# Attention phase: the order in which queries, keys, values and head spreading for coming images run on the tensor, scalar and GpSimd engines, with the waits on the shared projection bank

A Trainium2 kernel in raw Bass, reviewed for correctness before it was run.

## The reference

~~~python
import numpy as np
import jax
import jax.numpy as jnp
def _softmax(x, axis=-1):
    return jax.nn.softmax(x, axis=axis)
def _gelu(x):
    return jax.nn.gelu(x, approximate=True)
def _silu(x):
    return jax.nn.silu(x)
def _sigmoid(x):
    return jax.nn.sigmoid(x)
def _layernorm(x, axis=-1, eps=1e-05):
    m = jnp.mean(x, axis=axis, keepdims=True)
    v = jnp.var(x, axis=axis, keepdims=True)
    return (x - m) / jnp.sqrt(v + eps)
def _scatter_add(tgt, idx, src, axis=0):
    return tgt.at[idx].add(src)
def _segment_sum(src, seg, n):
    return jax.ops.segment_sum(src, seg, n)
kernel_name = 'mk_vit_tower_d1_tok_img512_r4_a7b2cb'
def setup_inputs(seed: int=0):
    np.random.seed(seed)
    _w = jnp.asarray
    def _rec_inputs():
        import jax
        import jax.numpy as jnp
        _rk = jax.random.key(seed)
        x = -0.000190493 + 0.999948 * jax.random.normal(jax.random.fold_in(_rk, 1), (64, 2, 104, 104), jnp.float32)
        return x
    x = _rec_inputs()
    def _L0_tok_setup():
        import jax, jax.numpy as jnp
        import numpy as np
        HP = 4
        PATCH = 8
        EPS = 1e-07
        def _shifts(x):
            h, w = (x.shape[2], x.shape[3])
            pad2 = ((0, 0), (0, 0))
            left_up = jnp.pad(x[:, :, HP:, :w - HP], pad2 + ((0, HP), (HP, 0)))
            right_up = jnp.pad(x[:, :, HP:, HP:], pad2 + ((0, HP), (0, HP)))
            left_down = jnp.pad(x[:, :, :h - HP, :w - HP], pad2 + ((HP, 0), (HP, 0)))
            right_down = jnp.pad(x[:, :, :h - HP, HP:], pad2 + ((HP, 0), (0, HP)))
            return (left_up, right_up, left_down, right_down)
        key = jax.random.key(seed)
        k1, k2, k3, k4 = jax.random.split(key, 4)
        B, C, S = (128, 2, 104)
        embed_dim = 128
        x = jax.random.normal(k1, (B, C, S, S), dtype=jnp.float32)
        gamma = 1.0 + 0.05 * jax.random.normal(k2, (10, S, S), dtype=jnp.float32)
        beta = 0.05 * jax.random.normal(k3, (10, S, S), dtype=jnp.float32)
        W = 0.02 * jax.random.normal(k4, (embed_dim, 10, PATCH, PATCH), dtype=jnp.float32)
        b = jnp.zeros((embed_dim,), dtype=jnp.float32)
        return {'x': x, 'gamma': gamma, 'beta': beta, 'W': W, 'b': b}
    _L0_tok_all = _L0_tok_setup()
    _L0_tok_in = {k: v for k, v in _L0_tok_all.items() if k in ('gamma', 'beta', 'W', 'b')}
    del _L0_tok_all
    def _L0_attn_setup():
        import jax, jax.numpy as jnp
        import numpy as np
        B, S, D = (2, 512, 128)
        H = 8
        G = 4
        LAMBDA_INIT = 0.2
        EPS = 1e-05
        key = jax.random.key(seed)
        ks = jax.random.split(key, 16)
        n = jax.random.normal
        return {'x': n(ks[0], (B, S, D), jnp.float32), 'K1_w': n(ks[1], (D, D), jnp.float32) * 0.02, 'K1_b': n(ks[2], (D,), jnp.float32) * 0.02, 'Q1_w': n(ks[3], (D, D), jnp.float32) * 0.02, 'K2_w': n(ks[4], (D, D), jnp.float32) * 0.02, 'K2_b': n(ks[5], (D,), jnp.float32) * 0.02, 'Q2_w': n(ks[6], (D, D), jnp.float32) * 0.02, 'V_w': n(ks[7], (D, D), jnp.float32) * 0.02, 'lambda_q1': n(ks[8], (H, 1), jnp.float32), 'lambda_k1': n(ks[9], (H, 1), jnp.float32), 'lambda_q2': n(ks[10], (H, 1), jnp.float32), 'lambda_k2': n(ks[11], (H, 1), jnp.float32), 'gn_w': jnp.ones((D,), jnp.float32), 'gn_b': jnp.zeros((D,), jnp.float32), 'out_w': n(ks[12], (D, D), jnp.float32) * 0.02, 'out_b': n(ks[13], (D,), jnp.float32) * 0.02}
    _L0_attn_all = _L0_attn_setup()
    _L0_attn_in = {k: v for k, v in _L0_attn_all.items() if k in ('K1_w', 'K1_b', 'Q1_w', 'K2_w', 'K2_b', 'Q2_w', 'V_w', 'lambda_q1', 'lambda_k1', 'lambda_q2', 'lambda_k2', 'gn_w', 'gn_b', 'out_w', 'out_b')}
    del _L0_attn_all
    def _L0_ffn_setup():
        import jax, jax.numpy as jnp
        import numpy as np
        K = 2
        key = jax.random.key(seed)
        k1, k2, k3, k4 = jax.random.split(key, 4)
        B, L, D, H, E = (8, 256, 128, 256, 16)
        x = jax.random.normal(k1, (B, L, D), dtype=jnp.float32)
        W_gate = jax.random.normal(k2, (D, E), dtype=jnp.float32) * 0.02
        W1 = jax.random.normal(k3, (E, D, H), dtype=jnp.float32) * 0.02
        W2 = jax.random.normal(k4, (E, H, D), dtype=jnp.float32) * 0.02
        return {'x': x, 'W_gate': W_gate, 'W1': W1, 'W2': W2}
    _L0_ffn_all = _L0_ffn_setup()
    _L0_ffn_in = {k: v for k, v in _L0_ffn_all.items() if k in ('W_gate', 'W1', 'W2')}
    del _L0_ffn_all
    return {'x': x, 'L0_tok_gamma': _L0_tok_in['gamma'], 'L0_tok_beta': _L0_tok_in['beta'], 'L0_tok_W': _L0_tok_in['W'], 'L0_tok_b': _L0_tok_in['b'], 'L0_attn_K1_w': _L0_attn_in['K1_w'], 'L0_attn_K1_b': _L0_attn_in['K1_b'], 'L0_attn_Q1_w': _L0_attn_in['Q1_w'], 'L0_attn_K2_w': _L0_attn_in['K2_w'], 'L0_attn_K2_b': _L0_attn_in['K2_b'], 'L0_attn_Q2_w': _L0_attn_in['Q2_w'], 'L0_attn_V_w': _L0_attn_in['V_w'], 'L0_attn_lambda_q1': _L0_attn_in['lambda_q1'], 'L0_attn_lambda_k1': _L0_attn_in['lambda_k1'], 'L0_attn_lambda_q2': _L0_attn_in['lambda_q2'], 'L0_attn_lambda_k2': _L0_attn_in['lambda_k2'], 'L0_attn_gn_w': _L0_attn_in['gn_w'], 'L0_attn_gn_b': _L0_attn_in['gn_b'], 'L0_attn_out_w': _L0_attn_in['out_w'], 'L0_attn_out_b': _L0_attn_in['out_b'], 'L0_ffn_W_gate': _L0_ffn_in['W_gate'], 'L0_ffn_W1': _L0_ffn_in['W1'], 'L0_ffn_W2': _L0_ffn_in['W2']}
def reference(x, L0_tok_gamma, L0_tok_beta, L0_tok_W, L0_tok_b, L0_attn_K1_w, L0_attn_K1_b, L0_attn_Q1_w, L0_attn_K2_w, L0_attn_K2_b, L0_attn_Q2_w, L0_attn_V_w, L0_attn_lambda_q1, L0_attn_lambda_k1, L0_attn_lambda_q2, L0_attn_lambda_k2, L0_attn_gn_w, L0_attn_gn_b, L0_attn_out_w, L0_attn_out_b, L0_ffn_W_gate, L0_ffn_W1, L0_ffn_W2):
    import jax
    import jax.numpy as jnp
    def _L0_tok_ref(x, gamma, beta, W, b):
        import jax, jax.numpy as jnp
        import numpy as np
        HP = 4
        PATCH = 8
        EPS = 1e-07
        def _shifts(x):
            h, w = (x.shape[2], x.shape[3])
            pad2 = ((0, 0), (0, 0))
            left_up = jnp.pad(x[:, :, HP:, :w - HP], pad2 + ((0, HP), (HP, 0)))
            right_up = jnp.pad(x[:, :, HP:, HP:], pad2 + ((0, HP), (0, HP)))
            left_down = jnp.pad(x[:, :, :h - HP, :w - HP], pad2 + ((HP, 0), (HP, 0)))
            right_down = jnp.pad(x[:, :, :h - HP, HP:], pad2 + ((HP, 0), (0, HP)))
            return (left_up, right_up, left_down, right_down)
        lu, ru, ld, rd = _shifts(x)
        concat = jnp.concatenate((x, lu, ru, ld, rd), axis=1)
        mean = jnp.mean(concat, axis=(1, 2, 3), keepdims=True)
        var = jnp.var(concat, axis=(1, 2, 3), keepdims=True)
        normed = (concat - mean) * jax.lax.rsqrt(var + EPS)
        normed = normed * gamma[None] + beta[None]
        y = jax.lax.conv_general_dilated(normed, W, window_strides=(PATCH, PATCH), padding='VALID', dimension_numbers=('NCHW', 'OIHW', 'NCHW'))
        y = y + b[None, :, None, None]
        B, E = (y.shape[0], y.shape[1])
        y = y.reshape(B, E, -1).transpose(0, 2, 1)
        return y
    def _L0_attn_ref(x, K1_w, K1_b, Q1_w, K2_w, K2_b, Q2_w, V_w, lambda_q1, lambda_k1, lambda_q2, lambda_k2, gn_w, gn_b, out_w, out_b):
        import jax, jax.numpy as jnp
        import numpy as np
        B, S, D = (2, 512, 128)
        H = 8
        G = 4
        LAMBDA_INIT = 0.2
        EPS = 1e-05
        b, s, d = x.shape
        hd = d // H
        def heads(t):
            return t.reshape(b, s, H, hd).transpose(0, 2, 1, 3)
        q1 = heads(x @ Q1_w.T)
        k1 = heads(x @ K1_w.T + K1_b)
        q2 = heads(x @ Q2_w.T)
        k2 = heads(x @ K2_w.T + K2_b)
        v = heads(x @ V_w.T)
        scale = hd ** 0.5
        a1 = jax.nn.softmax(jnp.einsum('bhqd,bhkd->bhqk', q1, k1) / scale, axis=-1)
        a2 = jax.nn.softmax(jnp.einsum('bhqd,bhkd->bhqk', q2, k2) / scale, axis=-1)
        lam = jnp.exp(lambda_q1 * lambda_k1) - jnp.exp(lambda_q2 * lambda_k2) + LAMBDA_INIT
        attn = a1 - lam.reshape(1, H, 1, 1) * a2
        o = jnp.einsum('bhqk,bhkd->bhqd', attn, v)
        o = o.transpose(0, 2, 1, 3).reshape(b, s, d)
        xc = o.transpose(0, 2, 1).reshape(b, G, d // G, s)
        mu = xc.mean(axis=(2, 3), keepdims=True)
        var = xc.var(axis=(2, 3), keepdims=True)
        xn = ((xc - mu) * jax.lax.rsqrt(var + EPS)).reshape(b, d, s)
        xn = xn * gn_w[None, :, None] + gn_b[None, :, None]
        y = xn.transpose(0, 2, 1) @ out_w.T + out_b
        return y
    def _L0_ffn_ref(x, W_gate, W1, W2):
        import jax, jax.numpy as jnp
        import numpy as np
        K = 2
        B, L, D = x.shape
        E = W_gate.shape[1]
        xf = x.reshape(-1, D)
        T = xf.shape[0]
        probs = jax.nn.softmax(xf @ W_gate, axis=-1)
        top_g, top_i = jax.lax.top_k(probs, K)
        gates = jnp.zeros((T, E), dtype=x.dtype).at[jnp.arange(T)[:, None], top_i].set(top_g)
        def step(y, params):
            W1e, W2e, ge = params
            h = jax.nn.gelu(xf @ W1e, approximate=False)
            return (y + ge[:, None] * (h @ W2e), None)
        y0 = jnp.zeros((T, D), dtype=x.dtype)
        y, _ = jax.lax.scan(step, y0, (W1, W2, gates.T))
        return y.reshape(B, L, D)
    h = _L0_tok_ref(x, L0_tok_gamma, L0_tok_beta, L0_tok_W, L0_tok_b)
    h = h + _L0_attn_ref(_layernorm(h, axis=-1), L0_attn_K1_w, L0_attn_K1_b, L0_attn_Q1_w, L0_attn_K2_w, L0_attn_K2_b, L0_attn_Q2_w, L0_attn_V_w, L0_attn_lambda_q1, L0_attn_lambda_k1, L0_attn_lambda_q2, L0_attn_lambda_k2, L0_attn_gn_w, L0_attn_gn_b, L0_attn_out_w, L0_attn_out_b)
    h = h + _L0_ffn_ref(_layernorm(h, axis=-1), L0_ffn_W_gate, L0_ffn_W1, L0_ffn_W2)
    return h
_drawn_inputs = setup_inputs
def setup_inputs(seed=0):
    import zlib
    import numpy as np
    out = dict(_drawn_inputs(seed))
    spreads = {'L0_tok_b': (0.0, 0.1), 'L0_attn_gn_w': (1.0, 0.2), 'L0_attn_gn_b': (0.0, 0.1)}
    factors = {'L0_attn_K1_w': 3.548,
     'L0_attn_K1_b': 8.0,
     'L0_attn_Q1_w': 3.614,
     'L0_attn_K2_w': 4.668,
     'L0_attn_K2_b': 8.0,
     'L0_attn_Q2_w': 4.569,
     'L0_ffn_W_gate': 7.171,
     'L0_ffn_W1': 6.777,
     'L0_ffn_W2': 6.561}
    for name, (base, spread) in spreads.items():
        noise = np.random.default_rng([zlib.crc32(name.encode()), seed]).standard_normal(out[name].shape)
        drawn = base * np.exp(spread * noise) if base else spread * noise
        out[name] = jnp.asarray(drawn.astype(out[name].dtype))
    for name, factor in factors.items():
        out[name] = (out[name] * factor).astype(out[name].dtype)
    return out
~~~

## The kernel before

This version passed the check below.

Parts that the change does not touch are left out, as marked.

~~~python
import concourse.bass as bass
from concourse import mybir
from concourse.bass import ds
from contextlib import ExitStack
F32 = mybir.dt.float32
BF16 = mybir.dt.bfloat16
U32 = mybir.dt.uint32
I32 = mybir.dt.int32
ALU = mybir.AluOpType
ACT = mybir.ActivationFunctionType
AX = mybir.AxisListType
B, C, S = 64, 2, 104
PATCH, HALF = 8, 4
NP = S // PATCH
NT = NP * NP
ND = NP + 1
V = 5
D = 128
GB = 8
NG = B // GB
GT = GB * NT
TT = 104
TPG = GT // TT
NTILES = NG * TPG
TOKENS = B * NT
IMG = PATCH * S
DPAD = IMG + S + IMG + HALF
def wait_value(eng, sem, value, met):
    if met is not None and not isinstance(value, int):
        value = eng.snap(eng.to_reg(value))
        eng.wait_ge(met, 1)
    eng.wait_ge(sem, value)
def wait_count(eng, sem, per, b, n, met=None):
    value = per * b + n
    if isinstance(value, int) and value <= 0:
        return
    wait_value(eng, sem, value, met)
# ... lines 38 to 54 left out
def sb_of(nc, ctx, prefix):
    return lambda name, shape, dt=F32: ctx.enter_context(nc.sbuf_tensor(f"{prefix}_{name}", shape, dt))
def ps_of(nc, ctx, prefix):
    return lambda name, shape, dt=F32: ctx.enter_context(nc.psum_tensor(f"{prefix}_{name}", shape, dt))
def sem_of(nc, ctx, prefix):
    return lambda name: ctx.enter_context(nc.semaphore(f"{prefix}_{name}"))
def token_phase(nc, x, gamma, beta, tok_w, tok_b, edge_masks, ident, hid, xt):
    ctx = ExitStack()
    with ctx:
# ... lines 64 to 125 left out
        FILLS = 8
        XFILLS = 4
        PIX_LINKS = 6
        GD = 6
        GP = GB - GD
# ... lines 131 to 139 left out
        def _(sp):
# ... lines 141 to 146 left out
            def load(g, i, u):
                if isinstance(g, int) and g < 2:
                    sp.wait_ge(s_init, 1)
                wait_count(sp, s_cols, 2, g - 2, 2)
                img = x[ds(g * GB, GB)] if not isinstance(g, int) else x[g * GB:(g + 1) * GB]
                for c in range(C):
                    sp.dma_start(raw_p[u][:, c, :], img[:, c].rearrange("b (p i) w -> b p (i w)", i=PATCH))\
# ... lines 154 to 165 left out
        LOADS = 16 * C * 4
        @block.gpsimd
        def _(pool):
# ... lines 169 to 202 left out
            def body(g, i, u):
                left = NG if not isinstance(g, int) else NG - g
                times_gamma(g, u)
                if left > 2:
                    order(g + 2, i + 1, u)
                if left > 1:
                    image_power(g + 1)
                token_power(g)
# ... lines 211 to 220 left out
        def _(pe):
            pe.wait_ge(s_const, 96)
            pe.wait_ge(s_init, 1)
            def turn(g):
                for f, (kind, q0, n) in enumerate(fills()):
                    if f in (0, 4):
                        wait_count(pe, s_cols, 2, g, 1 + f // 4)
                    wait_count(pe, s_tpe, FILLS, g, f - 3)
                    cols, rows = (cols_p, GB * NP) if kind == "p" else (cols_d, GB * ND)
                    for q in range(n):
                        ins = pe.transpose(tp[f % 4][:, q, 0:rows],
# ... lines 232 to 256 left out
            def body(g, i, u):
                left = NG if not isinstance(g, int) else NG - g
                past = not (isinstance(g, int) and g == 0)
                for k in range(XFILLS - 1):
                    embed(g, k)
                    if past:
                        turn_normed(g - 1, k)
                if past:
                    turn_normed(g - 1, XFILLS - 1)
                if left > 2:
                    turn(g + 2)
                embed(g, XFILLS - 1)
                if left > 1:
                    stats(g + 1)
            for v in range(V):
# ... lines 272 to 287 left out
        def _(act):
            act.wait_ge(s_const, 96)
            def evict(g, u):
                wait_count(act, s_gam, GD, g - 2, GD)
                wait_count(act, s_gamp, GP, g - 2, GP)
                for f, (kind, q0, n) in enumerate(fills()):
                    wait_count(act, s_tp, FILLS, g, f + 1)
                    src = tp[f % 4]
                    if kind == "p":
                        ins = act.activation(pat[u][:, :, :, q0:q0 + n].rearrange("p b a q -> p q (b a)"),
                                             src[:, 0:n, 0:GB * NP], ACT.Copy)
                    else:
                        out = dia[u][:, :, :, :].rearrange("p b a q -> p q a b")
                        src = src[:, :, 0:GB * ND].rearrange("p q (a b) -> p q a b", b=GB)
                        lo, hi = q0, q0 + n
                        if lo == 0:
                            act.activation(out[:, 0], src[:, 0], ACT.Copy, scale=masks[:, 0:1])
                            lo = 1
                        if hi == ND:
                            act.activation(out[:, NP], src[:, NP - q0], ACT.Copy, scale=masks[:, 1:2])
                            hi = NP
                        ins = act.activation(out[:, lo:hi], src[:, lo - q0:hi - q0], ACT.Copy)
                    ins.then_inc(s_tpe, 1)
            def normalise(g, u):
                wait_count(act, s_shift, 1, g, 1)
                for b in range(GB):
                    for buf in (pat[u], dia[u]):
                        ins = act.activation(buf[:, b, :, :], buf[:, b, :, :], ACT.Identity,
                                             bias=shift[:, b:b + 1], scale=rstd[:, b:b + 1])
                    ins.then_inc(s_norm, 1)
            def normalise_tokens(g):
                wait_count(act, s_tshift, 1, g, 1)
                for k in range(XFILLS + 1):
                    if k < XFILLS:
                        for t in range(4 * k, min(4 * k + 4, TPG)):
                            ins = act.activation(xl[k % 2][:, t - 4 * k, :],
                                                 hid[:, ds(g * TPG + t, 1), :].rearrange("p o d -> p (o d)"),
                                                 ACT.Identity, bias=tshift[:, t:t + 1], scale=trstd[:, t:t + 1])
                        ins.then_inc(s_xl, 1)
                    if k > 0:
# ... lines 328 to 331 left out
            def body(g, i, u):
                left = NG if not isinstance(g, int) else NG - g
                if not (isinstance(g, int) and g == 0):
                    normalise_tokens(g - 1)
                if left > 2:
                    evict(g + 2, u)
                if left > 1:
                    normalise(g + 1, 1 - u)
            evict(0, 0)
# ... lines 341 to 345 left out
        def _(dve):
# ... lines 347 to 401 left out
            def body(g, i, u):
                more = not (isinstance(g, int) and g + 1 >= NG)
                pix = Chain(dve, s_pix, PIX_LINKS, g + 1)
                times_gamma(g, u, range(2))
                if not (isinstance(g, int) and g == 0):
                    token_shift(g - 1)
                times_gamma(g, u, range(2, GD))
                put(g, 0)
                if more:
                    pixel_stats(g + 1, 1 - u, range(GB // 2))
                put(g, 1)
                if more:
                    pixel_sums(pixel_stats(g + 1, 1 - u, range(GB // 2, GB)), pix.link)
                put(g, 2)
                if more:
                    pixel_var(g + 1, pix.link)
                    pix.end()
                put(g, 3)
                put(g, 4)
                if more:
                    pixel_shift(g + 1)
                put(g, 5)
# ... lines 424 to 438 left out
H = 8
HD = D // H
HP = H // 2
A = 2
KA, KB = 128, NT - 128
KBP = 64
ODD = KA + KBP
TAILS = ((0, 2, 4), (1, 3, 5), (6, 7))
SLOTS = H + len(TAILS)
UNIT = 3
STEPS = -(-SLOTS // UNIT)
FLIPS = -(-SLOTS // 2)
PVS = HP + 1
def slots_of(j):
    return range(UNIT * j, min(UNIT * j + UNIT, SLOTS))
def attention_phase(nc, proj_w, k_bias, head_mask, lam_in, ident, xt):
    ctx = ExitStack()
    with ctx:
# ... lines 457 to 469 left out
        rcp = sb("rcp", [128, A, SLOTS])
        prob = sb("prob", [128, STEPS, A, UNIT, NT])
        att = sb("att", [128, FLIPS, ODD + NT])
        flip = sb("flip", [128, FLIPS, 3, 128])
        va = [sb(f"va{u}", [128, HP, 2, 2 * HD]) for u in range(2)]
        vb = [sb(f"vb{u}", [128, HP, 2 * HD]) for u in range(2)]
        vc = [sb(f"vc{u}", [128, 96]) for u in range(2)]
        bx = ps("bx", [128, 512])
        bs = [ps(f"bs{i}", [128, 512]) for i in range(4)]
        bt = [ps(f"bt{i}", [128, 512]) for i in range(2)]
        bo = ps("bo", [128, 512])
        s_const = sem("const")
        s_zero = sem("zero")
        s_lam = sem("lam")
        s_xc = sem("xc")
        s_q, s_qe = sem("q"), sem("qe")
        s_k, s_ke = sem("k"), sem("ke")
        s_kt = sem("kt")
        s_v, s_ve = sem("v"), sem("ve")
        s_qm = sem("qm")
        s_s = sem("s")
        s_mx = sem("mx")
        s_p = sem("p")
        s_rcp = sem("rcp")
        s_sc = sem("sc")
        s_comb = sem("comb")
        s_t, s_te = sem("t"), sem("te")
        s_pv = sem("pv")
        s_o = sem("o")
        s_dve = sem("dve")
        UNITS = A * STEPS
        LINKS = STEPS
        block = ctx.enter_context(nc.Block())
        @block.sync
        def _(sp):
            for dst, src in ((w[:, :, :], proj_w), (kbias[:, :], k_bias), (hmask[:, :], head_mask),
                             (lam4[:, :, :], lam_in)):
                sp.dma_start(dst, src).then_inc(s_const, 16)
        CONST = 16 * 4
        @block.gpsimd
        def _(pool):
            for u in range(2):
                for t in (xc[u][:, NT:], qm[u][:, :, H:, :], va[u][:, :, :, :], vb[u][:, :, :], vc[u][:, :]):
                    pool.memset(t, 0.0)
            ins = pool.memset(att[:, :, :], 0.0)
            ins.then_inc(s_zero, 1)
            pool.wait_ge(s_zero, 1)
            pool.wait_ge(s_const, CONST)
            def fetch(b, u):
                wait_count(pool, s_v, 1, b - 2, 1, met=s_const)
                pool.tensor_copy(xc[u][:, 0:NT], xt[:, ds(b * NT, NT)]).then_inc(s_xc, 1)
            def spread(b, u, a, part):
                if a == 0 and part == 0:
                    wait_count(pool, s_qe, 1, b, 1)
                    wait_count(pool, s_s, UNITS, b - 2, UNITS)
                hs = slice(part * HP, (part + 1) * HP)
                ins = pool.tensor_tensor(qm[u][:, a, hs, :], qf[u][:, a, 0:KA].unsqueeze(1).broadcast_to([128, HP, KA]),
                                         hmask[:, hs].unsqueeze(2).broadcast_to([128, HP, KA]), ALU.mult)
                if part == 1:
                    for i, heads in enumerate(TAILS):
                        n, hs = len(heads), slice(heads[0], heads[-1] + 1, heads[1] - heads[0])
                        ins = pool.tensor_tensor(
                            qm[u][:, a, H + i, 0:n * KB].rearrange("p (h n) -> p h n", n=KB),
                            qf[u][:, a, KA:NT].unsqueeze(1).broadcast_to([128, n, KB]),
                            hmask[:, hs].unsqueeze(2).broadcast_to([128, n, KB]), ALU.mult)
                if a == A - 1 and part == 1:
                    ins.then_inc(s_qm, 1)
            def scale(b, j):
                wait_count(pool, s_rcp, STEPS, b, j + 1)
                m = len(slots_of(j))
                tiles = prob[:, j, 1, 0:m, :]
                pool.tensor_tensor(tiles, tiles, rcp[:, 1, UNIT * j:UNIT * j + m].unsqueeze(2).broadcast_to([128, m, NT]),
                                   ALU.mult).then_inc(s_sc, 1)
            def wrap(b, u):
                wait_count(pool, s_ke, 1, b, 1, met=s_const)
                pool.tensor_copy(kf[u][:, :, 0:KB], kf[u][:, :, NT:]).then_inc(s_kt, 1)
            def body(b, i, u):
                more = not (isinstance(b, int) and b + 2 >= B)
                scale(b, 0)
                if more:
                    fetch(b + 2, u)
                for j in range(1, STEPS):
                    scale(b, j)
                    if more and j > 1:
                        spread(b + 2, u, 0, j - 2)
                if more:
                    spread(b + 2, u, 1, 0)
                    spread(b + 2, u, 1, 1)
                    wrap(b + 2, u)
            for b in range(2):
                fetch(b, b)
            for b in range(2):
                for a in range(A):
                    for part in range(2):
                        spread(b, b, a, part)
                wrap(b, b)
            rounds(pool, B, 2, 2, body)
        @block.tensor
        def _(pe):
            pe.wait_ge(s_const, CONST)
            pe.wait_ge(s_zero, 1)
            def queries(b, u):
                wait_count(pe, s_xc, 1, b, 1)
                wait_count(pe, s_ve, 1, b - 1, 1)
                for a in range(A):
                    ins = pe.matmul(bx[:, a * NT:(a + 1) * NT], w[:, a, :], xc[u][:, 0:NT], start=True, stop=True)
                ins.then_inc(s_q, 1)
            def keys(b, u):
                wait_count(pe, s_qe, 1, b, 1)
                for a in range(A):
                    ins = pe.matmul(bx[:, a * NT:(a + 1) * NT], w[:, 2 + a, :], xc[u][:, 0:NT], start=True, stop=True)
                ins.then_inc(s_k, 1)
            def values(b, u):
                wait_count(pe, s_ke, 1, b, 1)
                pe.matmul(bx[:, 0:D], xc[u][:, 0:KA], w[:, 4, :], start=True, stop=True)
                pe.matmul(bx[0:KBP, D:2 * D], xc[u][:, KA:], w[:, 4, :], start=True, stop=True)
                pe.matmul(bx[KBP:, D:2 * D], xc[u][:, KA:], w[:, 4, :], start=True, stop=True).then_inc(s_v, 1)
            def score(b, u, j):
                if j == 0:
                    wait_count(pe, s_qm, 1, b, 1)
                    wait_count(pe, s_kt, 1, b, 1)
                for a in range(A):
                    n = A * j + a
                    wait_count(pe, s_p, UNITS, b, n - 3)
                    for s, t in enumerate(slots_of(j)):
                        k0 = 0 if t % 2 else KB
                        ins = pe.matmul(bs[n % 4][:, s * NT:(s + 1) * NT], qm[u][:, a, t, :], kf[u][:, a, k0:k0 + NT],
                                        start=True, stop=True)
                    ins.then_inc(s_s, 1)
            def turn(b, j):
                done = min(SLOTS, UNIT * (j + 1))
                for k in range(FLIPS):
                    if not UNIT * j < min(2 * k + 2, SLOTS) <= done:
                        continue
                    wait_count(pe, s_comb, STEPS, b, j + 1)
                    wait_count(pe, s_te, FLIPS, b, k - 1)
                    for c, col in enumerate((0, KA, ODD + KB)[:3 if 2 * k + 1 < SLOTS else 2]):
                        ins = pe.transpose(bt[k % 2][:, c * 128:(c + 1) * 128], att[:, k, col:col + 128], ident[0][:, :])
                    ins.then_inc(s_t, 1)
            def weigh(b, u, g):
                wait_count(pe, s_te, FLIPS, b, g + 1 if g < HP else FLIPS)
                if g == 0:
                    wait_count(pe, s_ve, 1, b, 1)
                    wait_count(pe, s_o, 1, b - 1, 1)
                if g < HP:
                    out = bo[32 * g:32 * g + 32, 0:KA]
                    for o in range(2):
                        pe.matmul(out, va[u][:, g, o, :], flip[:, g, 2 * o, :], start=o == 0, stop=False)
                    ins = pe.matmul(out, vb[u][:, g, :], flip[:, g, 1, :], start=False, stop=True)
                else:
                    for g in range(HP):
                        out = bo[32 * g:32 * g + 32, KA:NT]
                        for o in range(2):
                            i = next(i for i, heads in enumerate(TAILS) if 2 * g + o in heads)
                            at = KB * TAILS[i].index(2 * g + o)
                            pe.matmul(out, va[u][:, g, o, :], flip[:, HP + i // 2, 2 * (i % 2), at:at + KB],
                                      start=o == 0, stop=False)
                        if g < HP - 1:
                            ins = pe.matmul(out, vb[u][:, g, :], flip[:, HP, 1, KB * g:KB * g + KB], start=False, stop=True)
                        else:
                            for o in range(2):
                                ins = pe.matmul(out, vc[u][:, 32 * o:32 * o + 32], flip[:, HP + 1, 1, KB * o:KB * o + KB],
                                                start=False, stop=o == 1)
                ins.then_inc(s_pv, 1)
            def body(b, i, u):
                left = B if not isinstance(b, int) else B - b
                past = not (isinstance(b, int) and b == 0)
                score(b, u, 2)
                if past:
                    turn(b - 1, 3)
                    weigh(b - 1, 1 - u, 3)
                if left > 1:
                    values(b + 1, 1 - u)
                score(b, u, 3)
                turn(b, 0)
                if past:
                    weigh(b - 1, 1 - u, HP)
                if left > 1:
                    score(b + 1, 1 - u, 0)
                if left > 2:
                    queries(b + 2, u)
                turn(b, 1)
                weigh(b, u, 0)
                if left > 1:
                    score(b + 1, 1 - u, 1)
                if left > 2:
                    keys(b + 2, u)
                turn(b, 2)
                weigh(b, u, 1)
                weigh(b, u, 2)
            queries(0, 0)
            keys(0, 0)
            values(0, 0)
            queries(1, 1)
            keys(1, 1)
            score(0, 0, 0)
            score(0, 0, 1)
            rounds(pe, B, 2, 2, body)
            turn(B - 1, 3)
            weigh(B - 1, 1, 3)
            weigh(B - 1, 1, HP)
        @block.scalar
        def _(act):
            act.wait_ge(s_const, CONST)
            act.wait_ge(s_zero, 1)
            def queries(b, u):
                wait_count(act, s_q, 1, b, 1)
                wait_count(act, s_qm, 1, b - 2, 1)
                act.activation(qf[u][:, :, :], bx[:, 0:A * NT].rearrange("p (a n) -> p a n", a=A), ACT.Copy,
                               scale=HD ** -0.5).then_inc(s_qe, 1)
            def keys(b, u):
                wait_count(act, s_k, 1, b, 1)
                wait_count(act, s_s, UNITS, b - 2, UNITS)
                for a in range(A):
                    ins = act.activation(kf[u][:, a, KB:], bx[:, a * NT:(a + 1) * NT], ACT.Identity,
                                         bias=kbias[:, a:a + 1])
                ins.then_inc(s_ke, 1)
            def values(b, u):
                wait_count(act, s_v, 1, b, 1)
                wait_count(act, s_pv, PVS, b - 2, PVS)
                v = bx[:, 0:2 * D].rearrange("p (t g o d) -> p t g o d", t=2, g=HP, o=2)
                act.activation(va[u][:, :, 0, 0:HD], v[:, 0, :, 0, :], ACT.Copy)
                act.activation(va[u][:, :, 1, HD:], v[:, 0, :, 1, :], ACT.Copy)
                act.activation(vb[u][0:KBP, :, 0:HD], v[0:KBP, 1, :, 0, :], ACT.Copy)
                act.activation(vc[u][0:KBP, :].rearrange("p (o c) -> p o c", o=2)[:, :, 0:HD], v[0:KBP, 1, HP - 1, :, :],
                               ACT.Copy)
                act.activation(vb[u][KBP:, :, HD:], v[KBP:, 1, :, 1, :], ACT.Copy).then_inc(s_ve, 1)
            def exps(b, j):
                wait_count(act, s_comb, STEPS, b - 1, j + 1)
                for a in range(A):
                    n = A * j + a
                    wait_count(act, s_mx, UNITS, b, n + 1)
                    for s, t in enumerate(slots_of(j)):
                        ins = act.activation(prob[:, j, a, s, :], bs[n % 4][:, s * NT:(s + 1) * NT], ACT.Exp,
                                             bias=nmax[:, a, t:t + 1], accum_out=rsum[:, a, t:t + 1])
                    ins.then_inc(s_p, 1)
            def body(b, i, u):
                left = B if not isinstance(b, int) else B - b
                exps(b, 1)
                exps(b, 2)
                if left > 1:
                    values(b + 1, 1 - u)
                exps(b, 3)
                if left > 2:
                    queries(b + 2, u)
                if left > 1:
                    exps(b + 1, 0)
                if left > 2:
                    keys(b + 2, u)
            act.wait_ge(s_lam, 1)
            act.activation(lw[:, :, :], lw[:, :, :], ACT.Exp).then_inc(s_lam, 1)
            queries(0, 0)
            keys(0, 0)
            values(0, 0)
            queries(1, 1)
            keys(1, 1)
            exps(0, 0)
            rounds(act, B, 2, 2, body)
        @block.vector
        def _(dve):
            dve.wait_ge(s_zero, 1)
            dve.wait_ge(s_const, CONST)
            dve.tensor_tensor(lw[:, :, :], lam4[:, 0:2, :], lam4[:, 2:4, :], ALU.mult).then_inc(s_lam, 1)
            dve.wait_ge(s_lam, 2)
            dve.tensor_tensor(nlam[:, :], lw[:, 1, :], lw[:, 0, :], ALU.subtract).then_inc(s_lam, 1)
            dve.wait_ge(s_lam, 3)
            dve.tensor_scalar(nlam[:, :], nlam[:, :], -0.2, None, ALU.add).then_inc(s_lam, 1)
            dve.wait_ge(s_lam, 4)
            def reduce(b, j):
                m = len(slots_of(j))
                for a in range(A):
                    n = A * j + a
                    wait_count(dve, s_s, UNITS, b, n + 1)
                    dve.tensor_reduce(nmax[:, a, UNIT * j:UNIT * j + m],
                                      bs[n % 4][:, 0:m * NT].rearrange("p (s n) -> p s n", n=NT),
                                      AX.X, ALU.max, negate=True).then_inc(s_mx, 1)
            def factors(b, j, chain):
                cols = slice(UNIT * j, UNIT * j + len(slots_of(j)))
                wait_count(dve, s_p, UNITS, b, A * (j + 1))
                chain.link(dve.reciprocal(rcp[:, :, cols], rsum[:, :, cols]))
                dve.tensor_tensor(rcp[:, 1, cols], rcp[:, 1, cols], nlam[:, cols], ALU.mult).then_inc(s_rcp, 1)
            def combine(b, j):
                wait_count(dve, s_sc, STEPS, b, j + 1)
                wait_count(dve, s_t, FLIPS, b - 1, slots_of(j)[-1] // 2 + 1)
                for s, t in enumerate(slots_of(j)):
                    at = ODD * (t % 2)
                    ins = dve.scalar_tensor_tensor(out=att[:, t // 2, at:at + NT], in0=prob[:, j, 0, s, :],
                                                   scalar=rcp[:, 0, t:t + 1], in1=prob[:, j, 1, s, :],
                                                   op0=ALU.mult, op1=ALU.add)
                ins.then_inc(s_comb, 1)
            def evict(b, ks):
                for k in ks:
                    wait_count(dve, s_t, FLIPS, b, k + 1)
                    wait_count(dve, s_pv, PVS, b - 1, min(k, HP) + 1)
                    n = 3 * 128 if 2 * k + 1 < SLOTS else 2 * 128
                    dve.tensor_copy(flip[:, k, :, :].rearrange("p c q -> p (c q)")[:, 0:n], bt[k % 2][:, 0:n]).then_inc(s_te, 1)
            def put(b):
                wait_count(dve, s_pv, PVS, b, PVS)
                dve.tensor_copy(xt[:, ds(b * NT, NT)], bo[:, 0:NT]).then_inc(s_o, 1)
            def body(b, i, u):
                more = not (isinstance(b, int) and b + 1 >= B)
                chain = Chain(dve, s_dve, LINKS, b)
                past = not (isinstance(b, int) and b == 0)
                for j, done in enumerate(((4, 5), (0,), (1, 2), (3,))):
                    factors(b, j, chain)
                    if j + 2 < STEPS:
                        reduce(b, j + 2)
                    elif more:
                        reduce(b + 1, j + 2 - STEPS)
                    if j > 0:
                        evict(b, done)
                    elif past:
                        evict(b - 1, done)
                    combine(b, j)
                    if j == 1 and past:
                        put(b - 1)
                chain.end()
            reduce(0, 0)
            reduce(0, 1)
            rounds(dve, B, 2, 2, body)
            evict(B - 1, (4, 5))
            put(B - 1)
E = 16
K = 2
F = 256
ROW = D + 1
PT = 128
CAP = TOKENS + PT
MTILES = (K * TOKENS + E * (PT - 1)) // PT
XROWS = E * CAP + PT
NOWHERE = 1 << 20
def routing_phase(nc, gn, group_mean, out_w, out_b, gate_w, iotas, prefix, w12, ident, hid, xt, gates, table,
                  weights, xd):
    ctx = ExitStack()
    with ctx:
# ... lines 805 to 822 left out
        rstd = sb("rstd", [128, GB])
        scale = sb("scale", [128, GB])
        shift = sb("shift", [128, GB])
        xn = [sb(f"xn{u}", [128, GB, NT]) for u in range(2)]
# ... lines 827 to 849 left out
        skip = sb("skip", [1, E])
        past = sb("past", [1, MTILES, E])
        tab = sb("tab", [1, MTILES])
        padrow = sb("padrow", [1, E], I32)
# ... lines 854 to 889 left out
        PROJ_LINKS, GATE_LINKS = 11, 13 + TPG
        XF = 4
# ... lines 892 to 906 left out
        CONST = 160
        @block.gpsimd
        def _(pool):
# ... lines 910 to 928 left out
            def body(g, i, u):
                more = not (isinstance(g, int) and g + 1 >= NG)
                past = not (isinstance(g, int) and g == 0)
                if past:
                    send(g - 1, 1 - u, range(0, 4))
                token_power(g)
                if past:
                    send(g - 1, 1 - u, range(4, 8))
                if more:
                    image_power(g + 1)
                if past:
                    send(g - 1, 1 - u, range(8, TPG))
            image_power(0)
# ... lines 942 to 946 left out
        def _(pe):
# ... lines 948 to 981 left out
            def body(g, i, u):
                more = not (isinstance(g, int) and g + 1 >= NG)
                turn(g, u)
                logits(g)
                if more:
                    stats(g + 1)
                count(g)
                if more:
                    project(g + 1, 1 - u, range(XF))
            stats(0)
# ... lines 992 to 994 left out
        def _(act):
            act.wait_ge(s_const, CONST)
            def normalise(g, u):
                wait_count(act, s_shift, 1, g, 1)
                wait_count(act, s_cy, XF, g - 2, XF)
                for b in range(GB):
                    act.activation(xn[u][:, b, :], xt[:, ds((g * GB + b) * NT, NT)], ACT.Identity,
                                   bias=shift[:, b:b + 1], scale=scale[:, b:b + 1]).then_inc(s_xn, 1)
            def body(g, i, u):
                wait_count(act, s_lg, 1, g - 1, 1)
# ... lines 1005 to 1009 left out
                act.activation(prob[:, :, :], logit[:, :, :], ACT.Exp).then_inc(s_exp, 1)
                if not (isinstance(g, int) and g + 1 >= NG):
                    normalise(g + 1, 1 - u)
                for k in range(XF):
# ... lines 1014 to 1019 left out
        def _(dve):
# ... lines 1021 to 1038 left out
            def image_affine(g, link):
                wait_count(dve, s_rstd, 1, g, 1)
                wait_count(dve, s_xn, GB, g - 1, GB)
                link(dve.tensor_scalar(scale[:, :], rstd[:, :], gnw[:, 0:1], None, ALU.mult))
                link(dve.tensor_tensor(mm[:, :], ms[:, :, 0], scale[:, :], ALU.mult))
                dve.tensor_scalar(shift[:, :], mm[:, :], -1.0, gnw[:, 1:2], ALU.mult, ALU.add).then_inc(s_shift, 1)
            def residual(g, link):
# ... lines 1046 to 1068 left out
            def normalise(g, i, u, link):
                wait_count(dve, s_trstd, 1, g, 1)
                if isinstance(g, int):
                    if g >= 2:
                        dve.wait_ge(s_sc[u], 16 * K * TPG * (g // 2))
                else:
                    dve.wait_ge(s_sc[u], i * (16 * K * TPG))
                for t in range(TPG):
# ... lines 1077 to 1121 left out
            def body(g, i, u):
                more = not (isinstance(g, int) and g + 1 >= NG)
                proj, gate = Chain(dve, s_proj, PROJ_LINKS, g + 1), Chain(dve, s_gate, GATE_LINKS, g)
                if more:
                    image_stats(g + 1, proj.link)
                less_top(g, gate.link)
                if more:
                    image_var(g + 1, proj.link)
                best_two(g, gate.link)
                if more:
                    image_affine(g + 1, proj.link)
                places(g, u, gate.link)
                gate.end()
                if more:
                    residual(g + 1, proj.link)
                    normalise(g + 1, i + u, 1 - u, proj.link)
# ... lines 1138 to 1163 left out
            link(dve.tensor_scalar(skip[:, :], ntile[:, :], -float(PT), float(CAP), ALU.mult, ALU.add))
            link(dve.tensor_tensor(past[:, :, :], tile_no[:, :].unsqueeze(2).broadcast_to([1, MTILES, E]),
                                   cum[0][:, :].unsqueeze(1).broadcast_to([1, MTILES, E]), ALU.is_ge))
            link(dve.tensor_reduce(tab[:, :], past[:, :, :], AX.X, ALU.add))
            link(dve.tensor_scalar(table[0:1, 1, :], tab[:, :], float(E - 1), None, ALU.min))
            link(dve.tensor_tensor(past[:, :, :], past[:, :, :], skip[:, :].unsqueeze(1).broadcast_to([1, MTILES, E]),
                                   ALU.mult))
            link(dve.tensor_reduce(tab[:, :], past[:, :, :], AX.X, ALU.add))
            link(dve.scalar_tensor_tensor(out=tab[:, :], in0=tile_no[:, :], scalar=float(PT), in1=tab[:, :],
                                          op0=ALU.mult, op1=ALU.add))
            link(dve.tensor_scalar(table[0:1, 0, :], tab[:, :], float(E * CAP), None, ALU.min))
def expert_phase(nc, weights, ident, table, xd, yd):
    ctx = ExitStack()
    with ctx:
        sb, ps, sem = sb_of(nc, ctx, "e"), ps_of(nc, ctx, "e"), sem_of(nc, ctx, "e")
        R = 8
        YR = 4
        HR = 4
# ... lines 1182 to 1209 left out
        def ahead(t, i, u, n):
            if isinstance(t, int) and t + n >= MTILES:
                return None
            return t + n, i + (u + n) // R, (u + n) % R
        @block.sync
        def _(sp):
            def load(t, i, u):
                row = sp.value_load(table[0:1, 0, ds(t, 1)], min_val=0, max_val=E * CAP)
                if not (isinstance(t, int) and t < R):
                    sp.wait_ge(s_out[u], i * 16)
                sp.dma_start(xin[u][:, :], xd[ds(row, PT), :]).then_inc(s_in[u], 16)
# ... lines 1221 to 1277 left out
        def _(dve):
# ... lines 1279 to 1281 left out
            def body(t, i, u):
                if nxt := ahead(t, i, u, 3):
                    stage(*nxt)
                wait_count(dve, s_yp, 1, t, 1)
                if not (isinstance(t, int) and t < YR):
                    dve.wait_ge(s_out[(u + YR) % R], (i + (u >= YR)) * 16)
                dve.tensor_copy(ys[u % YR][:, :], yp[u % 2][:, 0:D]).then_inc(s_ys, 1)
# ... lines 1289 to 1304 left out
def combine_phase(nc, hid, gates, yd, out):
    ctx = ExitStack()
    with ctx:
        sb, sem = sb_of(nc, ctx, "c"), sem_of(nc, ctx, "c")
        N = 4
# ... lines 1310 to 1318 left out
        ROUNDS = NTILES // N
# ... lines 1320 to 1326 left out
        def _(dve):
            def body(r, i, u):
                dve.wait_ge(s_in[u], i * 16 + 16)
                if isinstance(r, int):
                    if i > 0:
                        dve.wait_ge(s_out[u], 16 * i)
                else:
                    dve.wait_ge(s_out[u], i * 16)
                for k, s in ((0, s_one), (1, s_two)):
                    for t in range(N):
                        row = hid[:, ds(r * N + t, 1), :] if k == 0 else res[u][:, t:t + 1, :]
                        if k:
                            wait_count(dve, s_one, N, r, t + 1)
# ... lines 1340 to 1352 left out
def vit_tower_kernel(nc, x, gamma, beta, tok_w, tok_b, edge_masks, ident_in, proj_w, k_bias, head_mask, lam, gn, group_mean, out_w, out_b, gate_w, iota_e, region, dest, tile_no, prefix,
                     w12, out):
    xd = nc.dram_tensor("routed_rows", [XROWS, ROW], F32, kind="Internal").ap()
    yd = nc.dram_tensor("expert_rows", [K * TOKENS, D], F32, kind="Internal").ap()
# ... lines 1357 to 1371 left out
def kernel(**inputs):
# ... lines 1373 to 1381 left out
    heads = (part[:, None] // HD == _np.arange(H)[None]).astype(_np.float32)
    head = _np.zeros((128, SLOTS), int)
    head[:, :H] = _np.arange(H)
    for i, hs in enumerate(TAILS):
# ... lines 1386 to 1415 left out
    for name, v in laid.items():
        v = _np.ascontiguousarray(v)
        arrays[f"in_{name}_dram"] = v
        args[name] = nc.dram_tensor(f"in_{name}_dram", v.shape, _mybir.dt.from_np(v.dtype), kind="ExternalInput").ap()
    args["out"] = nc.dram_tensor("out_0_dram", (B, NT, D), _mybir.dt.float32, kind="ExternalOutput").ap()
# ... lines 1421 to 1424 left out
~~~

## The change

The change moves the query and key projections of an image earlier in the attention pipeline. The queries and keys of image b+2 are issued early in round b, and the values of image b+1 follow them late in the same round. GpSimd fetches the next input first and spreads its head masking over two rounds, so that its work is interleaved evenly with the `scale` steps. The waits guarding the PSUM bank `bx` are re-indexed to the new order of queries, keys, values.

~~~diff
--- before.py
+++ after.py
@@ -543,20 +543,25 @@
             def wrap(b, u):
                 wait_count(pool, s_ke, 1, b, 1, met=s_const)
                 pool.tensor_copy(kf[u][:, :, 0:KB], kf[u][:, :, NT:]).then_inc(s_kt, 1)
             def body(b, i, u):
-                more = not (isinstance(b, int) and b + 2 >= B)
+                left = B if not isinstance(b, int) else B - b
+                past = not (isinstance(b, int) and b == 0)
+                if left > 2:
+                    fetch(b + 2, u)
                 scale(b, 0)
-                if more:
-                    fetch(b + 2, u)
-                for j in range(1, STEPS):
-                    scale(b, j)
-                    if more and j > 1:
-                        spread(b + 2, u, 0, j - 2)
-                if more:
-                    spread(b + 2, u, 1, 0)
-                    spread(b + 2, u, 1, 1)
-                    wrap(b + 2, u)
+                if past and left > 1:
+                    spread(b + 1, 1 - u, 1, 0)
+                scale(b, 1)
+                if past and left > 1:
+                    spread(b + 1, 1 - u, 1, 1)
+                    wrap(b + 1, 1 - u)
+                scale(b, 2)
+                if left > 2:
+                    spread(b + 2, u, 0, 0)
+                scale(b, 3)
+                if left > 2:
+                    spread(b + 2, u, 0, 1)
             for b in range(2):
                 fetch(b, b)
             for b in range(2):
                 for a in range(A):
@@ -569,9 +574,9 @@
             pe.wait_ge(s_const, CONST)
             pe.wait_ge(s_zero, 1)
             def queries(b, u):
                 wait_count(pe, s_xc, 1, b, 1)
-                wait_count(pe, s_ve, 1, b - 1, 1)
+                wait_count(pe, s_ve, 1, b - 2, 1)
                 for a in range(A):
                     ins = pe.matmul(bx[:, a * NT:(a + 1) * NT], w[:, a, :], xc[u][:, 0:NT], start=True, stop=True)
                 ins.then_inc(s_q, 1)
             def keys(b, u):
@@ -579,9 +584,9 @@
                 for a in range(A):
                     ins = pe.matmul(bx[:, a * NT:(a + 1) * NT], w[:, 2 + a, :], xc[u][:, 0:NT], start=True, stop=True)
                 ins.then_inc(s_k, 1)
             def values(b, u):
-                wait_count(pe, s_ke, 1, b, 1)
+                wait_count(pe, s_ke, 1, b if isinstance(b, int) and b + 1 >= B else b + 1, 1)
                 pe.matmul(bx[:, 0:D], xc[u][:, 0:KA], w[:, 4, :], start=True, stop=True)
                 pe.matmul(bx[0:KBP, D:2 * D], xc[u][:, KA:], w[:, 4, :], start=True, stop=True)
                 pe.matmul(bx[KBP:, D:2 * D], xc[u][:, KA:], w[:, 4, :], start=True, stop=True).then_inc(s_v, 1)
             def score(b, u, j):
@@ -637,32 +642,31 @@
                 score(b, u, 2)
                 if past:
                     turn(b - 1, 3)
                     weigh(b - 1, 1 - u, 3)
-                if left > 1:
-                    values(b + 1, 1 - u)
+                if left > 2:
+                    queries(b + 2, u)
                 score(b, u, 3)
                 turn(b, 0)
                 if past:
                     weigh(b - 1, 1 - u, HP)
+                if left > 2:
+                    keys(b + 2, u)
                 if left > 1:
                     score(b + 1, 1 - u, 0)
-                if left > 2:
-                    queries(b + 2, u)
                 turn(b, 1)
                 weigh(b, u, 0)
                 if left > 1:
+                    values(b + 1, 1 - u)
                     score(b + 1, 1 - u, 1)
-                if left > 2:
-                    keys(b + 2, u)
                 turn(b, 2)
                 weigh(b, u, 1)
                 weigh(b, u, 2)
             queries(0, 0)
             keys(0, 0)
-            values(0, 0)
             queries(1, 1)
             keys(1, 1)
+            values(0, 0)
             score(0, 0, 0)
             score(0, 0, 1)
             rounds(pe, B, 2, 2, body)
             turn(B - 1, 3)
@@ -706,24 +710,23 @@
             def body(b, i, u):
                 left = B if not isinstance(b, int) else B - b
                 exps(b, 1)
                 exps(b, 2)
-                if left > 1:
-                    values(b + 1, 1 - u)
+                if left > 2:
+                    queries(b + 2, u)
                 exps(b, 3)
                 if left > 2:
-                    queries(b + 2, u)
+                    keys(b + 2, u)
                 if left > 1:
                     exps(b + 1, 0)
-                if left > 2:
-                    keys(b + 2, u)
+                    values(b + 1, 1 - u)
             act.wait_ge(s_lam, 1)
             act.activation(lw[:, :, :], lw[:, :, :], ACT.Exp).then_inc(s_lam, 1)
             queries(0, 0)
             keys(0, 0)
-            values(0, 0)
             queries(1, 1)
             keys(1, 1)
+            values(0, 0)
             exps(0, 0)
             rounds(act, B, 2, 2, body)
         @block.vector
         def _(dve):
~~~

## The check

The check is the build for the chip, then a run in the instruction-level simulator with its race detector on. The run must end, and the outputs must be finite and agree with the reference within bounds. The ways it can end:

A. it passes
B. a data race: two accesses to the same memory (SBUF, PSUM or DRAM) that nothing orders, a PSUM bank conflict among them
C. a semaphore race: a wait that different increments can meet, or an increment or clear that is not ordered with a wait and can change what the wait sees
D. deadlock or hang: instructions wait on each other for ever, whether the build finds the cycle, the simulator stops, or the run times out
E. NaN or inf turns up in an output or on the way
F. wrong values: finite, but they differ from the reference by more than the check allows
G. a read of memory that was never written or still holds another tile's data, or an access out of bounds
H. the build refuses the kernel: no space, an operand or instruction that the hardware rules do not allow, or a check of the builder such as low-precision accumulation
I. the chip stops the program with an error

## The review, before the run

**`bx`, the one bank shared by all three projections (highest risk).** PE writes it in `queries`, `keys` and `values`; ACT evicts each result. Every PE write must therefore wait for the eviction of the previous use.

The new order on PE is q0, k0, q1, k1, v0 in the prologue. Then come q2, k2, v1 in round 0, q3, k3, v2 in round 1, and so on up to q63, k63, v62 in round 61 and v63 in round 62.

- `keys(b)` follows `queries(b)` and waits for `s_qe >= b+1`. Safe.
- `values(b)` follows `keys(b+1)` and waits for `s_ke >= b+2`. For b = 63 it waits for 64, the last value reached. Safe.
- `queries(b)` for b >= 2 follows `values(b-2)`. The new `wait_count(pe, s_ve, 1, b - 2, 1)` asks for `s_ve >= b-1`, which is that eviction. Safe.
- `queries(1, 1)` in the prologue follows `keys(0, 0)`, not a `values`. Its wait value is 1·(1−2)+1 = 0, and `wait_count` returns at `value <= 0`. The only remaining wait is `s_xc >= 2`. GpSimd satisfies it through `fetch(0)` and `fetch(1)`, which run back to back at the start and depend on nothing in `bx`.

At `queries(1)`, then, PE has finished k0 and incremented `s_k`. ACT wakes on `s_k >= 1` and starts two `Identity` activations that read `bx[:, 0:169]` and `bx[:, 169:338]`. PE goes straight on to write q1 over the same 338 columns. No wait on `s_ke >= 1` lies between the two.

The old order had v0 between them: `values(0)` waited on `s_ke >= 1` and `queries(1)` on `s_ve >= 1`. Both links are gone for this one step. The `s_qe >= 2` wait of `keys(1)` comes only after q1 has been written, so it does not help.

By the Trainium skill's page "PSUM — Partial Sum Buffer", a TensorE write and a ScalarE read of one bank and quadrant at the same time is a collision that the chip does not arbitrate. Here even the addresses are identical. If the run continued, image 0's keys would hold parts of image 1's queries.

**Other buffers.**
- `xc[u]`: `fetch(b+2)` waits for `s_v >= b+1`, the last reader of image b. Safe.
- `qf[u]`: ACT `queries(b+2)` waits for `s_qm >= b+1`. The increment still comes at a=1, part=1, now one round later. Safe.
- `qm[u]`: the first part of `spread(b+2)` waits for all scores of b. The later parts follow on the same queue. Safe.
- `kf[u]`: `keys(b+2)` waits for all 8 score units of b; `wrap` waits for `s_ke`; `score` waits for `s_kt` and `s_qm`. Safe.
- `va`, `vb`, `vc`: ACT `values(b+1)` waits for all 5 `s_pv` increments of b−1, and `weigh(b, u, 0)` waits for `s_ve >= b+1`. Safe.

**Counts.** GpSimd spreads images 0 and 1 in the prologue. Image 2 gets a=0 in round 0 and a=1 in round 1. Image 63 gets a=0 in round 61 and a=1 in round 62. Each image gets one `s_qm` and one `s_kt` increment.

**Deadlock.** `score(b+1, ·, 0)` in PE round b needs GpSimd past `scale(b, 1)`. That needs DVE `factors(b, 1)` and ACT `exps(b, 1)`, which rest on scores from round b−1. `values(b+1)` needs ACT `keys(b+2)`, which needs `score(b, u, 3)`, issued earlier by PE. ACT issues q, k, v in PE's order. No cycle was found.

**Build and numerics.** Shapes, dtypes and instructions are unchanged. The register waits keep their form.

**Least trust:** the prologue's `keys(0, 0)` followed by `queries(1, 1)`. The re-indexed wait fits the steady state but is empty at b = 1.

Chances: A 3%, B 91%, C 1%, D 2%, E 0.5%, F 1.5%, G 0.5%, H 0.3%, I 0.2%.

Forecast: B.

## The result

The version failed with a data race.

~~~text
PsumBankConflict: PSUM bank conflict (core 0): Activation READ(a_bx) and the earlier PE WRITE(a_bx) both use PSUM bank 0, partitions 0-31, and nothing orders them: the earlier instruction is PE instruction #872 and engine Activation is only synchronized with PE instructions through #870. Two engines may not access one 2048-byte PSUM bank within the same 32-partition quadrant at the same time, reads included and whether or not their bytes overlap (here partitions 0-127 on PE and 0-127 on Activation): the bank is one single-ported RAM per partition and the hardware does not arbitrate. On trn2 the NEFF runs to completion and NRT reports TRAINIUM_NC_ERROR_TYPE_PSUM_COLLISION (NRT_EXEC_COMPLETED_WITH_ERR, code 1004), a colliding read can return corrupted data and a colliding Activation or DVE write is mostly dropped; measured for every pairing of a PE write, an Activation read or write and a DVE read or write in one block, clean across quadrants and across banks. Order the two with a semaphore wait, or put them on different banks. (neuron-cc's scheduler fences such pairs, in a pass concourse does not run; Tile serializes the accesses to each PSUM bank.)
Prior Instruction I-3656 :  PE Matmult out=[dt.float32@a_bx_set+169:[[512, 128], [1, 169]]] in=[dt.float32@a_xc1_set:[[192, 128], [1, 169]], dt.float32@a_w_set+128:[[640, 128], [1, 128]]] start_tensor_calc=True stop_tensor_calc=True tile_size=(128, 128) tile_position=(0, 0)  update:S[a_q]++1
Current Instruction I-4379 : ACT Activation wait:S[a_k]>=1 out=[dt.float32@a_kf0_set+41:[[420, 128], [1, 169]]] in=[dt.float32@a_bx_set:[[512, 128], [1, 169]], dt.float32@a_kbias_set:[[2, 128], [1, 1]], 1, 0] func=ActivationFunctionType.Identity 
~~~

## The repair

A later version passed the same check. Against the failing version:

~~~diff
--- before.py
+++ after.py
@@ -657,18 +657,19 @@
                 weigh(b, u, 0)
                 if left > 1:
                     values(b + 1, 1 - u)
                     score(b + 1, 1 - u, 1)
                 turn(b, 2)
                 weigh(b, u, 1)
                 weigh(b, u, 2)
             queries(0, 0)
             keys(0, 0)
+            pe.wait_ge(s_ke, 1)
             queries(1, 1)
             keys(1, 1)
             values(0, 0)
             score(0, 0, 0)
             score(0, 0, 1)
             rounds(pe, B, 2, 2, body)
             turn(B - 1, 3)
             weigh(B - 1, 1, 3)
             weigh(B - 1, 1, HP)
~~~

## Why

**The fault.** All three projections of an image go through one PSUM bank. `bx = ps("bx", [128, 512])` is 512 fp32 values per partition, exactly 2048 bytes. PE writes it in `queries`, `keys` and `values`, and ACT reads each result out. Each PE write must therefore wait until ACT has finished reading the previous result.

The change reordered the prologue on PE from q0, k0, v0, q1, k1 to q0, k0, q1, k1, v0. It also loosened the wait in `queries` to `wait_count(pe, s_ve, 1, b - 2, 1)`. That index suits the rounds, where `queries(b+2)` follows `values(b)` in `bx`.

In the prologue, `queries(1, 1)` follows `keys(0, 0)`. Its wait value is 1·(1−2)+1 = 0, and `wait_count` returns without a wait on `if isinstance(value, int) and value <= 0`. The only other wait is on `s_xc`, which GpSimd raises after its fetches and which says nothing about `bx`.

**How the message comes about.**
1. `keys(0, 0)` issues two matmuls; the second increments `s_k`.
2. `queries(1, 1)` then issues two matmuls into the same bank. The printed prior instruction is the second of these: it reads `a_xc1`, takes weights at offset 128 (a = 1), writes `a_bx_set+169` and updates `a_q`. The tool calls it #872, so #871 is the a = 0 matmul and #870 is the last matmul of `keys(0, 0)`.
3. ACT, in `keys(0, 0)`, waits `S[a_k]>=1`. That orders it after #870 and no further, just as the message says. Its first activation reads `bx` columns 0 to 168 into `kf0` at column 41 (KB = 169 − 128).

In the reported pair the columns differ, but the bank and quadrants are the same, which is enough for the conflict. #871 is unordered by the same gap, and it writes the very columns that this activation reads.

Before the change, two links closed the gap. `values(0, 0)` waited for `s_ke >= 1`, and `queries(1, 1)` waited for `s_ve >= 1`.

**The repair.** It is one line, `pe.wait_ge(s_ke, 1)`, between `keys(0, 0)` and `queries(1, 1)`. ACT increments `s_ke` on the second of the two activations that read image 0's keys out of `bx`. PE therefore writes image 1's queries only after both reads. The true dependency is now enforced, so this is a cure and not a silencing of the check.

The line cannot close a cycle: ACT's `keys(0, 0)` needs only `s_k >= 1`, which PE has raised before it reaches the new wait, and what ACT needed earlier does not depend on image 1.

The repair contains nothing else. The new order of the rounds, the `b - 2` index, the new `s_ke` index in `values` and GpSimd's new schedule all remain, and that version passed. As far as the check shows, the fault was therefore confined to this one prologue step.

**Not settled.** The run stopped at the conflict, so what values the failing version would have produced was not run. Whether the reordering made the kernel faster is not shown either.

## On a chip

Yes, it can do harm: the tool message and the Trainium skill's page "PSUM — Partial Sum Buffer" both say that a TensorE write and a ScalarE read of one bank and quadrant at once are not arbitrated, end in status 1004 and can return corrupted data. Even without an overlap in time, the code lets the a = 0 query matmul of image 1 replace key columns of image 0 that ACT has not read yet. How often either happens on a chip was not run.

## The review in hindsight

The review was right in letter, place and cause. The deciding step was to list the uses of `bx` in issue order and put the prologue's number into the new wait: "Its wait value is 1·(1−2)+1 = 0, and `wait_count` returns at `value <= 0`." It then checked that the remaining `s_xc` and `s_qe` waits did not cover the gap. The tool's numbers, PE #872 against synchronization through #870, match that account.

For `values(63)` the verdict "Safe" was right, but the reason given was not the one that holds. That write follows `values(62)` in `bx`, and `s_ke >= 64` comes before ACT reads image 62's values. The order comes from `weigh(62, u, 0)`, which PE issues just before and which waits for `s_ve >= 63`.

One sentence claims more than the evidence carries: "image 0's keys would hold parts of image 1's queries" depends on timing and was not run. "Here even the addresses are identical" holds for the whole region and for the a = 0 matmul, while the pair that the tool printed has disjoint columns in one bank.

## What to carry to other kernels

When the users of a shared PSUM bank are reordered, list every use in issue order, prologue included, and check that each write waits for the read-out of the use just before it. A wait index that is right in the steady state can come to zero or less in the prologue and vanish, so put the small trip numbers into each re-indexed wait. Disjoint columns do not help: accesses by two engines to one bank and quadrant need an order.
